# A change to a kernel

A Trainium2 kernel in raw Bass. Each change is traced through the code before it is run; then its result is given, and at the end why.

## The inputs

From the reference program:

~~~python
kernel_name = 'mk_xattn_ffn_d2_seqx_r2_39b8f1'
~~~

The reference program's inputs, by name, type and shape:

~~~text
x: float32 [4, 2048, 512]
ctx_1024: float32 [4, 128, 512]
mask_Bx1xSxS2_bf0: bool [4, 1, 2048, 128]
L0_xattn_Wq: float32 [512, 512]
L0_xattn_bq: float32 [512]
L0_xattn_Wk: float32 [512, 512]
L0_xattn_bk: float32 [512]
L0_xattn_Wv: float32 [512, 512]
L0_xattn_bv: float32 [512]
L0_xattn_Wo: float32 [512, 512]
L0_xattn_bo: float32 [512]
L0_xattn_temperature: float32 [16, 1, 1]
L0_ffn_w1: float32 [2048, 512]
L0_ffn_b1: float32 [2048]
L0_ffn_w2: float32 [512, 2048]
L0_ffn_b2: float32 [512]
L1_xattn_wq_w: float32 [512, 512]
L1_xattn_wq_b: float32 [512]
L1_xattn_wk_w: float32 [512, 512]
L1_xattn_wk_b: float32 [512]
L1_xattn_wv_w: float32 [512, 512]
L1_xattn_wv_b: float32 [512]
L1_xattn_wo_w: float32 [512, 512]
L1_xattn_wo_b: float32 [512]
L1_xattn_ln_g: float32 [512]
L1_xattn_ln_b: float32 [512]
L1_ffn_weight: float32 [512, 512]
L1_ffn_aux_weight1: float32 [512, 512]
L1_ffn_aux_weight2: float32 [512, 512]
L1_ffn_bias: float32 [512]
~~~

## The kernel

This version passes the check below. Parts that the changes do not touch are left out, as marked.

~~~python
import itertools
from contextlib import ExitStack
from typing import NamedTuple
import numpy as np
import concourse.bass as bass
from concourse import mybir
F32, F32R, BF16, U8 = mybir.dt.float32, mybir.dt.float32r, mybir.dt.bfloat16, mybir.dt.uint8
ALU = mybir.AluOpType
ACT = mybir.ActivationFunctionType
AX = mybir.AxisListType.X
RMAX = bass.bass_isa.ReduceOp.max
P = 128
NB, SEQ, D, KEYS = 4, 2048, 512, 128
# ... lines 14 to 16 left out
KC = D // P
FC = F // P
TPG = 4
GPB = SEQ // (TPG * P)
TPB = TPG * GPB
# ... lines 22 to 26 left out
MAGIC = 12582912.0
def f32(ap):
    return ap.bitcast(F32)
# ... lines 30 to 32 left out
    def wait_ge(self, e, i):
        if not isinstance(i, int) or i >= 0:
            e.wait_ge(self.sem, (i + 1) * self.unit)
def row(ap, i):
# ... lines 37 to 39 left out
    return ap[bass.ds(i, 1)].rearrange(f"z a {' '.join(names)} -> (z a) {' '.join(names)}")
def three(e, out, a, b, first, last):
    (ah, al), (bh, bl) = a, b
    e.matmul(out, ah, bh, start=first, stop=False)
    e.matmul(out, ah, bl, start=False, stop=False)
    return e.matmul(out, al, bh, start=False, stop=last)
def cut(i):
    return slice(i * P, i * P + P)
def prepare(nc, A, scr, ident, identb):
    with ExitStack() as ctx:
        def sb(name, shape, dt=F32):
            return ctx.enter_context(nc.sbuf_tensor("p_" + name, shape, dt))
        def ev(name, unit=1):
            return Event(scr["sem"]("p_" + name), unit)
        bank = [ctx.enter_context(nc.psum_tensor(f"p_bank{i}", [P, 512], F32)) for i in range(6)]
        bankb = [ctx.enter_context(nc.psum_tensor(f"p_bankb{i}", [P, 1024], BF16)) for i in range(2)]
        raw = [scr["xb"][1], sb("raw", [P, KC, D]), scr["xb"][0]]
        slot = [scr["wo"], scr["wq"], [sb(f"slot{h}", [P, KC, D], F32R) for h in "hl"]]
        ctxT = [sb(f"ctxT{h}", [P, KC, NB * KEYS], F32R) for h in "hl"]
        t1 = ctxT
        k1 = [sb(f"k1{h}", [P, NB, D], F32R) for h in "hl"]
        v1 = [sb(f"v1{h}", [P, NB, D], F32R) for h in "hl"]
        stage = [sb(f"stage{i}", [P, D]) for i in range(4)]
        outs = [[sb(f"outs{i}{h}", [P, D], F32R) for h in "hl"] for i in range(4)]
        bd = [[[sb(f"bd{i}{c}{h}", [P, P], F32R) for h in "hl"] for c in range(KC)] for i in range(2)]
        bdf = [sb(f"bdf{i}", [P, P]) for i in range(KC)]
# ... lines 66 to 80 stand in the diff
            return A["L0_ffn_w1"][i * D:(i + 1) * D, :].rearrange("(j p) n -> p j n", p=P)
        def w2_rows(i):
# ... lines 83 to 118 stand in the diff
        e_centred, e_share, e_eye = ev("centred"), ev("share"), ev("eye")
        small = [(cols[:, 0, :], A["L0_xattn_bk"].rearrange("(c p) -> p c", p=P)),
# ... lines 121 to 127 stand in the diff
            def product(p, terms, n=D):
                if p >= 6:
                    if kinds[p - 6] == "m":
                        e_copied.wait_ge(e, by_act[p - 6])
                    else:
                        e_gone.wait_ge(e, by_dve[p - 6])
                for i, (a, b) in enumerate(terms):
                    last = three(e, bank[p % 6][:, 0:n], a, b, i == 0, i == len(terms) - 1)
                last.then_inc(*e_prod)
            def turn(q):
                which, i = divmod(q, 4)
                e_quant.wait_ge(e, q)
                e_identb.wait_ge(e, 0)
                for h in range(2):
                    e_turned.wait_ge(e, 2 * (q - 1) + h)
                    for m in (2 * h, 2 * h + 1):
                        for j in range(4):
                            part = qb[q % 3][:, m, cut(j)] if which else qb[q % 3][:, j, cut(m)]
# ... lines 146 to 153 stand in the diff
                e_stlo.wait_ge(e, 12 + b)
                for c in range(KC):
# ... lines 156 to 177 stand in the diff
                for c in range(KC):
                    e_bdl.wait_ge(e, KC * b + c)
# ... lines 180 to 211 stand in the diff
            def chunks():
                for q in range(KC):
                    for n, dst in ((0, ctxT), (1, slot[0])):
                        e_first[n][q].wait_ge(e, 0)
                        e.activation(dst[0][:, q, :], raw[n][:, q, :], ACT.Copy).then_inc(*e_chi)
            def weight(j, p_read):
                i = W_LOAD[j]
                if j == W_CENTRED:
                    e_centred.wait_ge(e, 0)
                else:
                    e_raw[i % ring].wait_ge(e, nth(i))
                e_prod.wait_ge(e, p_read)
                e.activation(slot[W_SLOT[j]][0][:], raw[i % ring][:], ACT.Copy).then_inc(*e_whi)
            def turned(q):
                which, i = divmod(q, 4)
                for h in range(2):
                    e_turn.wait_ge(e, 2 * q + h)
                    if which and h == 0:
                        e_wst[i % 2].wait_ge(e, i // 2 - 1)
                    ms = slice(2 * h, 2 * h + 2)
# ... lines 232 to 238 stand in the diff
                e_prod.wait_ge(e, p)
                e.activation(dst, bank[p % 6][:], ACT.Copy).then_inc(*e_half_hi)
            def blocks(b):
                for c in range(KC):
                    e_gone.wait_ge(e, by_dve[place["bd"][KC * b + c]])
# ... lines 244 to 273 stand in the diff
                else:
                    e_prod.wait_ge(e, place["mb"][b - 1])
                for c in range(KC):
# ... lines 277 to 283 stand in the diff
                    p = place["m"][KC * b + i]
                    e_prod.wait_ge(e, p)
                    if n < 4:
                        e_stlo.wait_ge(e, 12 + n)
                    else:
                        e_mout[n % 4].wait_ge(e, n // 4 - 1)
# ... lines 290 to 306 stand in the diff
        @block.vector
        def _(e):
            steps = [0]
            def chunks():
                for q in range(KC):
                    for n, dst in ((0, ctxT), (1, slot[0])):
                        e_chi.wait_ge(e, 2 * q + n)
                        e.tensor_tensor(dst[1][:, q, :], raw[n][:, q, :], f32(dst[0][:, q, :]), ALU.subtract).then_inc(*e_clo)
            def weight(j):
                i, dst = W_LOAD[j], slot[W_SLOT[j]]
                e_whi.wait_ge(e, j)
                e.tensor_tensor(dst[1][:], raw[i % ring][:], f32(dst[0][:]), ALU.subtract).then_inc(*e_wlo)
# ... lines 319 to 332 stand in the diff
                steps[0] += 1
            def quantise(q):
                which, i = divmod(q, 4)
                r, scale = raw[Q_LOAD[q] % ring], scr["sw2" if which else "sw1"]
                n, lo = (1, i) if which else (4, 4 * i)
                src = r[:].rearrange("p j n -> p (j n)") if which else r[:]
                inv = am[:, 1, lo:lo + n]
                e_raw[Q_LOAD[q] % ring].wait_ge(e, nth(Q_LOAD[q]))
                after(e.tensor_reduce(am[:, 0, lo:lo + n], src, AX, ALU.max, apply_absolute_value=True))
# ... lines 342 to 355 stand in the diff
                e_sthi.wait_ge(e, n - 4)
# ... lines 357 to 363 stand in the diff
                p = place[kind][i]
                e_half_hi.wait_ge(e, n)
                e.tensor_tensor(dst[1], bank[p % 6][:], f32(dst[0]), ALU.subtract).then_inc(*e_gone)
            def blocks(b):
# ... lines 368 to 379 stand in the diff
            e_zeroed.wait_ge(e, 0)
            for j in range(4):
# ... lines 382 to 436 stand in the diff
            for i in range(TPG):
                last = e.bn_stats(st[:, i, :], x0[:, i, :])
            last.then_inc(*e_bn)
# ... lines 440 to 442 left out
            last.then_inc(*e_mv)
            e_mv.wait_ge(e, 0)
            e.tensor_scalar(rs[:, 0:TPG], mv[:, :, 1], LN_EPS, None, ALU.add).then_inc(*e_var)
# ... lines 446 to 454 stand in the diff
            weight(9)
        @block.gpsimd
        def _(e):
            e.memset(ident[:], 0.0).then_inc(*e_zero)
            e_zero.wait_ge(e, 0)
            e.affine_select(out=ident[:], in_=ident[:], compare_op=ALU.not_equal, fill=1.0, base=0, pattern=[[-1, P]],
                            channel_multiplier=1).then_inc(*e_ident)
            e_ident.wait_ge(e, 0)
            e.tensor_copy(identb[:], ident[:]).then_inc(*e_identb)
# ... lines 464 to 469 stand in the diff
            for n in range(8):
                if n >= 4:
                    e_send[n % 4].wait_ge(e, 1)
                low(n, [x[:] for x in outs[n % 4]])
            for b in range(NB):
                low(8 + b, [x[:, b, :] for x in k1])
            for b in range(NB):
                low(12 + b, [x[:, b, :] for x in v1])
            for b in range(NB):
                for i in range(KC):
                    n = (KC + 1) * b + i
                    e_copied.wait_ge(e, KC * b + i)
                    e.tensor_tensor(stage[n % 4][:, cut(i)], stage[n % 4][:, cut(i)], ident[:], ALU.add).then_inc(*e_eye)
# ... lines 483 to 486 left out
        def _(e):
            def load(i):
                r = i % ring
                free = i - ring
                if free in W_LOAD:
                    e_wlo.wait_ge(e, W_LOAD.index(free))
                elif free in Q_LOAD:
                    e_quant.wait_ge(e, Q_LOAD.index(free))
                elif free >= 0:
# ... lines 496 to 502 stand in the diff
                    e.dma_start(scr["kt"][:, h, :, c, :].rearrange("b p n -> p b n"),
                                f32(outs[c][h][:]).rearrange("p (b n) -> p b n", b=NB)).then_inc(*e_send[c])
            def send_v(b):
                e_stlo.wait_ge(e, 4 + b)
                for h in range(2):
                    e.dma_start(scr["v"][b, h], f32(outs[b][h][:])).then_inc(*e_send[b])
            def send_m(b):
                for i in range(KC + 1):
# ... lines 511 to 513 left out
                    else:
                        e_gone.wait_ge(e, by_dve[place["mb"][b]])
                    e.dma_start(scr["m"][b, :, i, :], stage[n % 4][:]).then_inc(*e_mout[n % 4])
            def send_w2(i):
                u = i % 2
                e_turned.wait_ge(e, 2 * (4 + i) + 1)
                e.dma_start(scr["w2_dram"][:, :, cut(i)], wst[u][:].rearrange("p m (j n) -> p (m j) n", j=4)).then_inc(*e_wst[u])
            for q in range(KC):
# ... lines 522 to 554 stand in the diff
            for i in range(KC):
                e_gone.wait_ge(e, by_dve[place["wc"][i]])
                for h in range(2):
                    e.dma_start(scr["wc"][h, :, i, :], f32(outs[i][h][:])).then_inc(*e_send[i])
            for i in range(4):
                e_send[i].wait_ge(e, 5)
# ... lines 561 to 563 left out
            e_raw[20 % ring].wait_ge(e, nth(20))
            e_raw[21 % ring].wait_ge(e, nth(21))
def body_steps(e, fn, before, after, per=TPB):
    for kk in range(-before, per):
        fn(0, kk)
    with e.Fori(1, NB - 1) as b:
        for kk in range(per):
            fn(b, kk)
    for kk in range(per + after):
        fn(NB - 1, kk)
def there(b, off, per=TPB):
    return not isinstance(b, int) or 0 <= b * per + off < NB * per
def attend(nc, A, scr, ident):
    with ExitStack() as ctx:
        def sb(name, shape, dt=F32):
            return ctx.enter_context(nc.sbuf_tensor("a_" + name, shape, dt))
        def ev(name, unit=1):
            return Event(scr["sem"]("a_" + name), unit)
# ... lines 582 to 599 left out
        bq = sb("bq", [P, KC])
# ... lines 601 to 609 left out
        mvb = sb("mvb", [P, TPB, 2])
        mxb, rsb = sb("mxb", [P, TPB]), sb("rsb", [P, TPB])
        e_const, e_b = ev("const"), ev("bias", 16)
# ... lines 613 to 621 left out
        e_pv, e_vl, e_vs, e_chi, e_clo = ev("pv"), ev("vl"), ev("vs"), ev("chi"), ev("clo")
        e_o, e_xo, e_x1, e_bn1, e_st1 = ev("o"), ev("xbo"), ev("x1"), ev("bn1"), ev("stats1")
        e_mk = ev("mxkept")
        e_ve, e_half, e_v1, e_r1 = ev("var"), ev("half"), ev("var1"), ev("rstd1")
# ... lines 626 to 631 stand in the diff
            return idle_bank[kk + XT] if opening(b, kk) else x_bank
        def last_group(w):
            return isinstance(w, int) and w >= NT - 4
# ... lines 635 to 643 left out
        def _(e):
            def xt(b, kk):
                o = kk + XT
                if not there(b, o):
# ... lines 648 to 651 left out
                if there(b, kk + QUERY):
                    e_qlo.wait_ge(e, b * TPB + kk + QUERY)
                elif not opening(b, kk):
                    e_xlo.wait_ge(e, b * TPB + o - 1)
                bank = x_bank_of(b, kk)
                for t in range(TPG):
                    last = e.transpose(bank[:, t * P:t * P + P], xb[g % 2][:, t, k * P:k * P + P], ident[:])
                last.then_inc(*e_xt)
            def scores(b, kk, t):
                if not there(b, kk):
# ... lines 662 to 741 left out
        def _(e):
# ... lines 743 to 751 left out
            def exp(b, kk, t):
# ... lines 753 to 755 left out
                for j in range(4):
                    last = e.activation(pr[:, t, j, :], s_bank[t][:, j * P:j * P + P], ACT.Exp,
                                        bias=nmax[kk % 2][:, t, j:j + 1], accum_out=sums[kk % 2][:, t, j:j + 1])
# ... lines 759 to 806 left out
        def _(e):
# ... lines 808 to 814 left out
            def smax(b, kk, t):
# ... lines 816 to 818 left out
                e.tensor_reduce(nmax[kk % 2][:, t, :], s_bank[t][:].rearrange("p (j n) -> p j n", j=4),
                                           AX, ALU.max, negate=True).then_inc(*e_max)
            def rc(b, kk, t):
                if not there(b, kk):
# ... lines 823 to 825 left out
            def plo(b, kk, slot):
                o, t = tile(b, kk, slot)
                if not there(b, o):
                    return
                e_phi.wait_ge(e, 4 * (b * TPB + o) + t)
                at = slice(t * P, t * P + P)
                e.tensor_tensor(pT[1][:, :, at], pt_bank[t % 2][:].rearrange("p (j n) -> p j n", j=4),
                                           f32(pT[0][:, :, at]), ALU.subtract).then_inc(*e_plo)
            def qlo(b, kk):
                o = kk + QUERY
                if not there(b, o):
# ... lines 837 to 841 left out
                e.scalar_tensor_tensor(out=qT[o % 2][1][:], in0=x_bank[:], scalar=bq[:, c:c + 1],
                                                  in1=f32(qT[o % 2][0][:]), op0=ALU.add, op1=ALU.subtract).then_inc(*e_qlo)
            def vsum(b, kk):
                o = kk - VALUE
                if not there(b, o):
                    return
                u = b * TPB + o
                e_clo.wait_ge(e, u - 1)
                for i in range(2):
                    e_vl.wait_ge(e, 2 * u + i)
                    at = slice(64 * i, 64 * i + 64)
                    e.tensor_tensor(cs[at, :], v_bank[i][at, :], vl[at, :], ALU.add).then_inc(*e_vs)
            def x1(b, kk):
                o = kk - ADD
# ... lines 856 to 864 stand in the diff
                e.tensor_tensor_reduce(out=xr[o % 4][:], in0=out_bank(w)[:], in1=xr[o % 4][:], scale=1.0, scalar=-3.0e38,
                                       op0=ALU.add, op1=ALU.max, accum_out=mxb[:, o % TPB:o % TPB + 1]).then_inc(*e_x1)
            def x1_stats(b, kk):
                o = kk - ADD
                if not there(b, o):
# ... lines 870 to 873 left out
                e_bn1.wait_ge(e, w)
                e.memset(tick[:], 0.0)
                e.bn_aggr(mvb[:, o % TPB, :], st1[:]).then_inc(*e_st1)
# ... lines 877 to 888 stand in the diff
                    return
                g, G = o // 4, b * GPB + o // 4
                if isinstance(G, int) and G == 0:
# ... lines 892 to 901 left out
            def norm(b, kk):
                o = kk + NORM
                if o % 4 or not there(b, o):
# ... lines 905 to 909 left out
                for t in range(TPG):
                    last = e.tensor_scalar(xb[g % 2][:, t, :], xb[g % 2][:, t, :], mv[g % 2][:, t, 0:1],
                                           rs[g % 2][:, t:t + 1], ALU.subtract, ALU.mult)
                last.then_inc(*e_xn)
            def step(b, kk):
# ... lines 915 to 933 left out
                plo(b, kk, 2)
                smax(b, kk, 3)
# ... lines 936 to 942 stand in the diff
            e.memset(eps[:], LN_EPS).then_inc(*e_half)
            e_half.wait_ge(e, 0)
# ... lines 945 to 950 left out
            def prob(b, kk, t):
                if not there(b, kk):
# ... lines 953 to 955 left out
                e.tensor_tensor(p, p, rcp[kk % 2][:, t, :].unsqueeze(2).to_broadcast([P, 4, KEYS]), ALU.mult).then_inc(*e_pn)
            def xbo(b, kk):
                o = kk - WO
                if not there(b, o):
                    return
                e_xr[o % 4].wait_ge(e, b * (TPB // 4) + o // 4)
                e.tensor_tensor(xr[o % 4][:], xr[o % 4][:], bo[:], ALU.add).then_inc(*e_xo)
            def clo(b, kk):
                o = kk - VALUE
                if not there(b, o):
# ... lines 966 to 968 left out
                e.tensor_tensor(cT[g % 2][1][:, c, :], cs[:], f32(cT[g % 2][0][:, c, :]), ALU.subtract).then_inc(*e_clo)
            def rstd(b, kk):
                o = kk + LN_B
                if o % 4 or not there(b, o):
# ... lines 973 to 980 left out
            def rstd1(b, kk):
# ... lines 982 to 998 left out
        def _(e):
            def load(b, kk):
                o = kk + LOAD
                if o % 4 or not there(b, o):
                    return
                g, G = o // 4, b * GPB + o // 4
                if isinstance(G, int) and G < 2:
                    return
                e_xt.wait_ge(e, 4 * (G - 2) + 3)
                e.dma_start(xb[g % 2][:], row(x_g, G)).then_inc(*e_x[g % 2])
# ... lines 1009 to 1019 left out
            def vals(b, kk):
# ... lines 1021 to 1025 left out
                for h in range(2):
                    src = row(scr["v"], B)[h].rearrange("p (c j n) -> p c j n", c=KC, j=4)
                    for j in range(4):
                        at = 64 * (h ^ (j // 2)) + 32 * (j % 2)
# ... lines 1030 to 1055 left out
def rest(nc, A, scr, ident, identb, out):
    with ExitStack() as ctx:
        def sb(name, shape, dt=F32):
            return ctx.enter_context(nc.sbuf_tensor("f_" + name, shape, dt))
        def ev(name, unit=1):
            return Event(scr["sem"]("f_" + name), unit)
# ... lines 1062 to 1072 left out
        w1, w2, wc, rows, hm = (scr[n] for n in ("w1", "w2", "wch", "rows", "hmax"))
        hq = [w1[:].rearrange("p k (f n) -> p (k f) n", n=512),
              room[:, 0:8, :].bitcast(BF16).rearrange("p a (b n) -> p (a b) n", b=2)]
        xn2, xn3, V = ([room[:, i + j, :] for j in range(2)] for i in (8, 10, 12))
        square, row2 = room[:, 14, :], room[:, 15, :]
        RING, HR = 8, 4
# ... lines 1079 to 1083 left out
        ring = sb("ring", [P, RING, D])
        X = [ring[:, i, :] for i in range(RING)]
# ... lines 1086 to 1095 left out
        e_step, e_top, e_all, e_scale, e_bias = ev("step"), ev("top"), ev("all"), ev("scale"), ev("bias")
# ... lines 1097 to 1133 left out
        def _(e):
# ... lines 1135 to 1170 left out
            def turn(w, e_in, e_read, src, bank, e_done):
                if not 0 <= w < NT:
                    return
                e_in.wait_ge(e, w)
                e_read.wait_ge(e, w - 1)
                for k in range(KC):
                    last = e.transpose(bank[:, cut(k)], src[w % 2][:, cut(k)], ident[:])
                last.then_inc(*e_done)
# ... lines 1179 to 1219 left out
        def _(e):
            def relu(u):
# ... lines 1222 to 1225 left out
                for t in range(TPG):
                    at = slice(TPG * u + t, TPG * u + t + 1)
# ... lines 1228 to 1318 left out
        def _(e):
            steps = itertools.count()
            mean, rstd = scr["mean1"], scr["rstd1"]
            def after(ins):
                ins.then_inc(*e_step)
                e_step.wait_ge(e, next(steps))
            def quantise(u):
                if u >= NG:
                    return
                e_relu.wait_ge(e, u - 1)
                e_t.wait_ge(e, 2 * (u - 2) + 1)
                e.tensor_scalar(xn[u % 2][:], xb[u % 2][:], MAGIC, MAGIC, ALU.add, ALU.subtract).then_inc(*e_xn)
# ... lines 1331 to 1350 left out
            def rounded(n):
# ... lines 1352 to 1427 left out
            after(e.tensor_tensor(mx[:], scr["mx1"][:], mean[:], ALU.subtract))
# ... lines 1429 to 1436 left out
            e.scalar_tensor_tensor(out=scr["qb"][:], in0=mean[:], scalar=-1.0, in1=scr["qa"][:],
                                   op0=ALU.mult, op1=ALU.mult).then_inc(*e_scale)
# ... lines 1439 to 1501 left out
        def _(e):
# ... lines 1503 to 1531 left out
            def biased(w):
                if not 0 <= w < NT:
                    return
                e_xn2.wait_ge(e, w)
                e.tensor_tensor(X[w % RING], X[w % RING], rows[:, 1, :], ALU.add).then_inc(*e_xb)
# ... lines 1537 to 1552 left out
        def _(e):
# ... lines 1554 to 1561 left out
            def keep(u, s):
                if u == group(0) or 4 * (NG - 1 - u) + s in AT_HAND:
                    return
                e_mx.wait_ge(e, PAIRS * u + 2 * s + 1)
                e.dma_start(scr["hidden"][4 * u + s], hf[s][:]).then_inc(*e_keep[s])
# ... lines 1567 to 1582 left out
            def load(w):
                if not 0 <= w < NT:
                    return
                e_out[w % RING].wait_ge(e, w // RING - 1)
                if 4 <= w < 8:
                    e_hq.wait_ge(e, 1)
                e.dma_start(X[w % RING], scr["x1"][TPG * group(w // 4) + w % 4]).then_inc(*e_x[w % RING])
# ... lines 1590 to 1633 left out
def program(nc, A, out):
    def dram(name, shape, dt=F32):
        return nc.dram_tensor(name, shape, dt).ap()
    with ExitStack() as ctx:
        def sb(name, shape, dt=F32):
            return ctx.enter_context(nc.sbuf_tensor(name, shape, dt))
        scr = {"sem": lambda name: nc.alloc_semaphore(name=name)}
# ... lines 1641 to 1647 left out
        scr["mean1"], scr["rstd1"], scr["mx1"] = (sb(n, [P, NT]) for n in ("mean1", "rstd1", "mx1"))
        ident, identb = sb("ident", [P, P]), sb("identb", [P, P], BF16)
        scr["w1"] = sb("w1", [P, KC, F], BF16)
        with ExitStack() as early:
            for name in ("wq", "wo"):
                scr[name] = [early.enter_context(nc.sbuf_tensor(f"{name}{h}", [P, KC, D], F32R)) for h in "hl"]
            scr["xb"] = [early.enter_context(nc.sbuf_tensor(f"xb{i}", [P, TPG, D], F32)) for i in range(2)]
# ... lines 1655 to 1663 left out
        scr["rows"] = sb("rows", [P, 3, D])
# ... lines 1665 to 1689 left out
~~~

## The check

Each version is built for the chip and then run in the instruction-level simulator with its race detector on. The run must end, and the outputs must be finite and agree with the reference within bounds. A version can fail by a data race, a semaphore race, a deadlock, NaN or inf, wrong values, a read of memory that it has not written, or a refusal by the build. The simulator fills memory that was never written with NaN and refuses most reads of bytes that still belong to an earlier tile. The race detector takes semaphore waits and drains, with what follows from them, as order. Queue order serves between TensorE's matmuls and transposes, except in the row-tile case below; on another engine it does not order a compute instruction's write after an earlier compute instruction's read, whatever the distance. It also counts as data races, when nothing orders them, two engines on one PSUM bank and 32-partition quadrant, reads included; two matmuls from different row tiles of one tiling mode into one bank and quadrant; and two Pool instructions in which different Q7 cores both read or both write the same 16 partitions, the cores being counted from each operand's start partition. A wait on an engine's compute instruction covers its earlier compute instructions. Most reads of SBUF or PSUM bytes last written under another tensor's name are refused, padding included.

## Change 1, to the kernel above

~~~diff
--- before.py
+++ after.py
@@ -66,15 +66,14 @@
         diag = sb("diag", [P, P])
         cols = sb("cols", [P, 4, KC])
         bqrep = [sb(f"bqrep{h}", [P, KC, P], F32R) for h in "hl"]
-        bqf = sb("bqf", [P, KC, P])
+        dg = sb("dg", [P, KC, P])
         rows = sb("rows", [P, 3, D])
         qb = [sb(f"qb{i}", [P, 4, D], BF16) for i in range(3)]
         wst = [sb(f"wst{i}", [P, 4, D], BF16) for i in range(2)]
         am = sb("am", [P, 2, FC])
-        means, share = sb("means", [P, KC + 1]), sb("share", [P, 1])
+        means, share, whole = sb("means", [P, KC + 1]), sb("share", [P, 1]), sb("whole", [P, 1])
         ones = sb("ones", [P, P])
         st, mv, rs = sb("st", [P, TPG, 6]), sb("mv", [P, TPG, 2]), sb("rs", [P, 2 * TPG])
-        dg = bqf
         def plain(name):
             return A[name].rearrange("(c p) n -> p c n", p=P)
         def w1_rows(i):
@@ -83,36 +82,36 @@
             return A["L0_ffn_w2"][i * P:(i + 1) * P, :].rearrange("p (j n) -> p j n", j=4)
         x_rows = A["x"].rearrange("b (g p t) d -> (b g) p t d", p=P, t=TPG)
         ring = len(raw)
-        order = [plain("ctxT"), plain("WkT0"), plain("WvT0"), plain("WkT1"), w1_rows(0), plain("WvT1"), w1_rows(1),
-                 plain("WoT1"), plain("Wq1"), w1_rows(2), w1_rows(3), w2_rows(0), w2_rows(1), w2_rows(2), plain("A1T"),
-                 plain("A2"), w2_rows(3), plain("WT"), plain("WqT0"), plain("WoT0"), x_rows[0], x_rows[1]]
-        W_LOAD, W_SLOT = (2, 3, 5, 7, 8, 14, 15, 17, 18, 19), (1, 2, 0, 1, 2, 0, 1, 2, 1, 0)
-        W_CENTRED = W_LOAD.index(7)
-        Q_LOAD = (4, 6, 9, 10, 11, 12, 13, 16)
+        order = [plain("ctxT"), plain("WkT0"), plain("WvT0"), plain("WkT1"), plain("WvT1"), w1_rows(0), plain("WoT1"),
+                 plain("Wq1"), w1_rows(1), w1_rows(2), w1_rows(3), w2_rows(0), w2_rows(1), w2_rows(2), plain("A1T"),
+                 w2_rows(3), plain("A2"), plain("WT"), plain("WqT0"), plain("WoT0"), x_rows[0], x_rows[1]]
+        W_LOAD, W_SLOT = (2, 3, 4, 6, 7, 14, 16, 17, 18, 19), (1, 2, 0, 1, 2, 0, 1, 2, 1, 0)
+        W_CENTRED = W_LOAD.index(6)
+        Q_LOAD = (5, 8, 9, 10, 11, 12, 13, 15)
         def nth(i):
             return i // ring - (i % ring < 2)
-        kinds = ["K"] * KC + ["V"] * NB + ["k1"] * NB + ["v1"] * NB + ["bd"] * KC
+        kinds = ["K"] * KC + ["V"] * NB + ["k1"] * NB + ["v1"] * (NB - 1) + ["bd"] * KC + ["v1"]
         for b in range(NB):
             kinds += ["t1"] * KC + ["bd"] * KC * (b + 1 < NB) + ["m"] * KC + ["mb"]
-        kinds += ["t"] * KC + ["wc"] * 2 + ["row"] + ["wc"] * 2
+        kinds += ["t"] * KC + ["row"] + ["wc"] * KC
         place = {}
         for p, kind in enumerate(kinds):
             place.setdefault(kind, []).append(p)
         by_act = [sum(k == "m" for k in kinds[:p + 1]) - 1 for p in range(len(kinds))]
         by_dve = [sum(k != "m" for k in kinds[:p + 1]) - 1 for p in range(len(kinds))]
         e_first, e_raw = [[ev(f"first{i}{q}", 16) for q in range(KC)] for i in range(2)], [ev(f"raw{i}", 16) for i in range(ring)]
-        e_small, e_rows = ev("small", 16), ev("rows", 16)
+        e_small, e_rows, e_row3 = ev("small", 16), ev("rows", 16), ev("row3", 16)
         e_zero, e_ident, e_identb, e_ones, e_half, e_diag, e_zeroed = (
             ev(n) for n in ("zero", "ident", "identb", "ones", "half", "diag", "zeroed"))
         e_chi, e_clo, e_whi, e_wlo = ev("chunkhi"), ev("chunklo"), ev("weighthi"), ev("weightlo")
         e_rc, e_scale = ev("temprcp"), ev("tempscale")
-        e_bqf, e_bqh, e_bql = ev("bq"), ev("bqhi"), ev("bqlo")
+        e_bqh, e_bql = ev("bqhi"), ev("bqlo")
         e_prod, e_gone, e_copied = ev("product"), ev("bankread"), ev("bankcopied")
         e_sthi, e_stlo = ev("stagehi"), ev("stagelo")
         e_send = [ev(f"send{i}", 16) for i in range(4)]
         e_bdh, e_bdl = ev("bdhi"), ev("bdlo")
         e_half_hi = ev("halvehi")
-        e_step, e_quant = ev("quantstep"), ev("quantised")
+        e_step, e_round, e_quant, e_whole = ev("quantstep"), ev("rounded"), ev("quantised"), ev("whole")
         e_turn, e_turned = ev("turn"), ev("turned")
         e_wst, e_mout = [ev(f"w2out{i}", 16) for i in range(2)], [ev(f"mout{i}", 16) for i in range(4)]
         e_bn, e_mv, e_var, e_rstd, e_dg = ev("bn"), ev("mv"), ev("var"), ev("rstd"), ev("diagonal")
@@ -121,7 +120,7 @@
                  (cols[:, 1, :], A["temp"].rearrange("(c p) -> p c", p=P)),
                  (cols[:, 3, :], A["L1_xattn_wq_b"].rearrange("(c p) -> p c", p=P))]
         ROWS = ("L0_xattn_bv", "L1_xattn_wk_b", "L1_xattn_wv_b", "L1_xattn_wo_b")
-        TURNS, PARTS = ((1,), (2,), (3, 4), (5, 6)), ((1,), (2, 3), (4, 5), (6,))
+        PARTS, AHEAD, BEHIND = ((1, 2), (3, 4), (5, 6), (7,)), (0, 2, 4, 6), (1, 3, 5, None)
         block = ctx.enter_context(nc.Block())
         @block.tensor
         def _(e):
@@ -146,8 +145,8 @@
                             at = (m % 2) * D + j * P
                             last = e.transpose(bankb[h][:, at:at + P], part, identb[:])
                     last.then_inc(*e_turn)
-            def rows_of(kind, s):
-                for b in range(NB):
+            def rows_of(kind, s, bs=range(NB)):
+                for b in bs:
                     product(place[kind][b], [([x[:, q, cut(b)] for x in ctxT], [x[:, q, :] for x in slot[s]])
                                              for q in range(KC)])
             def blocks(b):
@@ -156,22 +155,21 @@
                     lo = min(c * P, D - 2 * P)
                     product(place["bd"][KC * b + c], [([x[:, b, cut(c)] for x in v1], [x[:, b, lo:lo + 2 * P] for x in k1])],
                             2 * P)
-            for c in range(KC):
-                p = place["K"][c]
-                for q in range(KC):
-                    if c == 0:
-                        e_clo.wait_ge(e, 2 * q + 1)
-                    last = three(e, bank[p % 6][:], [x[:, q, cut(c)] for x in slot[0]], [x[:, q, :] for x in ctxT],
+            for q in range(KC):
+                e_clo.wait_ge(e, 2 * q + 1)
+                for c in range(KC):
+                    last = three(e, bank[place["K"][c]][:], [x[:, q, cut(c)] for x in slot[0]], [x[:, q, :] for x in ctxT],
                                  q == 0, q == KC - 1)
-                last.then_inc(*e_prod)
+                    if q == KC - 1:
+                        last.then_inc(*e_prod)
             e_wlo.wait_ge(e, 0)
             rows_of("V", 1)
             e_wlo.wait_ge(e, 1)
             rows_of("k1", 2)
             e_wlo.wait_ge(e, 2)
-            rows_of("v1", 0)
+            rows_of("v1", 0, range(NB - 1))
             blocks(0)
-            turn(0)
+            rows_of("v1", 0, (NB - 1,))
             for b in range(NB):
                 if b == 0:
                     e_wlo.wait_ge(e, 3)
@@ -180,32 +178,33 @@
                     product(place["t1"][KC * b + c], [([x[:] for x in bd[b % 2][c]], [x[:, c, :] for x in slot[1]])])
                 if b + 1 < NB:
                     blocks(b + 1)
+                turn(AHEAD[b])
                 if b == 0:
                     e_wlo.wait_ge(e, 4)
-                    e_bql.wait_ge(e, 0)
                 e_gone.wait_ge(e, by_dve[place["t1"][KC * b + KC - 1]])
                 for i in range(KC):
                     product(place["m"][KC * b + i], [([x[:, c, cut(i)] for x in slot[2]], [x[:, c, :] for x in t1])
                                                      for c in range(KC)])
+                if b == 0:
+                    e_bql.wait_ge(e, 0)
                 product(place["mb"][b], [([x[:, c, :] for x in bqrep], [x[:, c, :] for x in t1]) for c in range(KC)])
-                for q in TURNS[b]:
-                    turn(q)
+                if b + 1 < NB:
+                    turn(BEHIND[b])
             e_wlo.wait_ge(e, 6)
             for i in range(KC):
                 product(place["t"][i], [([x[:, q, cut(i)] for x in slot[0]], [x[:, q, :] for x in slot[1]])
                                         for q in range(KC)])
+            turn(7)
+            p = place["row"][0]
+            e_ones.wait_ge(e, 0)
+            e_dg.wait_ge(e, 0)
+            e_gone.wait_ge(e, by_dve[p - 6])
+            for c in range(KC):
+                last = e.matmul(bank[p % 6][:, cut(c)], ones[:], dg[:, c, :], start=True, stop=True)
+            last.then_inc(*e_prod)
             e_wlo.wait_ge(e, 7)
             e_gone.wait_ge(e, by_dve[place["t"][KC - 1]])
             for i in range(KC):
-                if i == 2:
-                    turn(7)
-                    p = place["row"][0]
-                    e_ones.wait_ge(e, 0)
-                    e_dg.wait_ge(e, 0)
-                    e_gone.wait_ge(e, by_dve[p - 6])
-                    for c in range(KC):
-                        last = e.matmul(bank[p % 6][:, cut(c)], ones[:], dg[:, c, :], start=True, stop=True)
-                    last.then_inc(*e_prod)
                 product(place["wc"][i], [([x[:, q, cut(i)] for x in slot[2]], [x[:, q, :] for x in t1]) for q in range(KC)])
         @block.scalar
         def _(e):
@@ -232,7 +231,7 @@
                     dst = wst[i % 2][:, ms, :] if which else scr["w1"][:, ms, i * D:(i + 1) * D]
                     e.activation(dst, bankb[h][:].rearrange("p (m n) -> p m n", m=2), ACT.Copy).then_inc(*e_turned)
             def staged(n, dst):
-                e_gone.wait_ge(e, n)
+                e_gone.wait_ge(e, by_dve[place[("K", "V", "k1", "v1")[n // 4]][n % 4]])
                 e.activation(dst, stage[n % 4][:], ACT.Copy).then_inc(*e_sthi)
             def halve(kind, n, dst):
                 p = place[kind][n]
@@ -244,30 +243,36 @@
                     if c == 0 and b >= 2:
                         e_prod.wait_ge(e, place["t1"][KC * (b - 1) - 1])
                     e.activation(bd[b % 2][c][0][:], bdf[c][:], ACT.Copy).then_inc(*e_bdh)
+            def quantised(q):
+                e_round.wait_ge(e, q)
+                e_turn.wait_ge(e, 2 * (q - 3) + 1)
+                e.activation(qb[q % 3][:], raw[Q_LOAD[q] % ring][:], ACT.Identity, bias=whole[:]).then_inc(*e_quant)
             chunks()
-            with nc.allow_non_contiguous_dma(reason="few small vectors"):
-                for o, i in small:
-                    e.dma_start(o, i).then_inc(*e_small)
             weight(0, -1)
+            weight(1, -1)
             for c in range(KC):
-                staged(c, outs[c % 4][0][:])
-            e_bqf.wait_ge(e, 0)
-            e.activation(bqrep[0][:], bqf[:], ACT.Copy).then_inc(*e_bqh)
-            weight(1, -1)
-            for b in range(NB):
+                staged(c, outs[c][0][:])
+            weight(2, place["K"][-1])
+            for b in range(2):
                 e_send[b].wait_ge(e, 1)
                 staged(4 + b, outs[b][0][:])
-            weight(2, place["K"][-1])
-            for b in range(NB):
+            e_whole.wait_ge(e, 0)
+            quantised(0)
+            for b in range(2, NB):
+                e_send[b].wait_ge(e, 1)
+                staged(4 + b, outs[b][0][:])
+            for b in range(2):
                 staged(8 + b, k1[0][:, b, :])
             weight(3, place["V"][-1])
-            for b in range(2):
-                staged(12 + b, v1[0][:, b, :])
+            for b in range(2, NB):
+                staged(8 + b, k1[0][:, b, :])
             weight(4, place["k1"][-1])
-            for b in range(2, NB):
+            for b in range(NB - 1):
                 staged(12 + b, v1[0][:, b, :])
             blocks(0)
-            turned(0)
+            staged(12 + NB - 1, v1[0][:, NB - 1, :])
+            e_small.wait_ge(e, len(small) - 1)
+            e.activation(bqrep[0][:], cols[:, 3, :].unsqueeze(2).to_broadcast([P, KC, P]), ACT.Copy).then_inc(*e_bqh)
             for b in range(NB):
                 if b == 0:
                     e_prod.wait_ge(e, place["v1"][-1])
@@ -277,7 +282,8 @@
                     halve("t1", KC * b + c, t1[0][:, c, :])
                 if b + 1 < NB:
                     blocks(b + 1)
-                else:
+                turned(AHEAD[b])
+                if b + 1 == NB:
                     weight(5, place["v1"][-1])
                 for i in range(KC):
                     n = (KC + 1) * b + i
@@ -290,17 +296,18 @@
                     if n == 0:
                         e_share.wait_ge(e, 0)
                     e.activation(stage[n % 4][:], bank[p % 6][:], ACT.Identity, bias=share[:]).then_inc(*e_copied)
-                if b + 1 == NB:
-                    weight(6, place["t1"][-1])
-                for q in TURNS[b]:
-                    turned(q)
+                    if i in (0, 2) and i // 2 < len(PARTS[b]):
+                        quantised(PARTS[b][i // 2])
+                    if i == 2 and b + 1 == NB:
+                        weight(6, place["t1"][-1])
+                if b + 1 < NB:
+                    turned(BEHIND[b])
             weight(7, place["mb"][-1])
             for i in range(KC):
                 halve("t", i, t1[0][:, i, :])
+            turned(7)
             weight(8, place["t"][-1])
             for i in range(KC):
-                if i == 2:
-                    turned(7)
                 e_send[i].wait_ge(e, 3)
                 halve("wc", i, outs[i][0][:])
             weight(9, place["t"][-1])
@@ -319,14 +326,17 @@
             def centre(i):
                 r = raw[i % ring]
                 e_raw[i % ring].wait_ge(e, nth(i))
-                e_rows.wait_ge(e, 3)
-                e.tensor_reduce(means[:, 0:KC], r[:], AX, ALU.add)
-                after(e.tensor_reduce(means[:, KC:KC + 1], rows[:, 0, :], AX, ALU.add))
-                after(e.tensor_scalar(means[:], means[:], -1.0 / D, None, ALU.mult))
-                e.tensor_scalar(rows[:, 0, :], rows[:, 0, :], means[:, KC:KC + 1], None, ALU.add)
+                after(e.tensor_reduce(means[:, 0:KC], r[:], AX, ALU.add))
+                after(e.tensor_scalar(means[:, 0:KC], means[:, 0:KC], -1.0 / D, None, ALU.mult))
                 for c in range(KC):
                     last = e.tensor_scalar(r[:, c, :], r[:, c, :], means[:, c:c + 1], None, ALU.add)
                 last.then_inc(*e_centred)
+            def centre_row():
+                e_row3.wait_ge(e, 0)
+                mean = means[:, KC:KC + 1]
+                after(e.tensor_reduce(mean, rows[:, 0, :], AX, ALU.add))
+                after(e.tensor_scalar(mean, mean, -1.0 / D, None, ALU.mult))
+                after(e.tensor_scalar(rows[:, 0, :], rows[:, 0, :], mean, None, ALU.add))
             def after(ins):
                 ins.then_inc(*e_step)
                 e_step.wait_ge(e, steps[0])
@@ -342,14 +352,11 @@
                 after(e.tensor_scalar(scale[:, lo:lo + n], am[:, 0, lo:lo + n], Q_EPS, 1.0 / 127.0, ALU.max, ALU.mult))
                 after(e.reciprocal(inv, scale[:, lo:lo + n]))
                 if which:
-                    after(e.tensor_scalar(r[:], r[:], inv, MAGIC, ALU.mult, ALU.add))
+                    e.tensor_scalar(r[:], r[:], inv, MAGIC, ALU.mult, ALU.add).then_inc(*e_round)
                 else:
-                    for j in range(3):
-                        e.tensor_scalar(r[:, j, :], r[:, j, :], am[:, 1, lo + j:lo + j + 1], MAGIC, ALU.mult, ALU.add)
-                    after(e.tensor_scalar(r[:, 3, :], r[:, 3, :], am[:, 1, lo + 3:lo + 4], MAGIC, ALU.mult, ALU.add))
-                after(e.tensor_scalar(r[:], r[:], MAGIC - 128.0, MAGIC + 127.0, ALU.max, ALU.min))
-                e_turn.wait_ge(e, 2 * (q - 3) + 1)
-                e.tensor_scalar(qb[q % 3][:], r[:], MAGIC, None, ALU.subtract).then_inc(*e_quant)
+                    for j in range(4):
+                        last = e.tensor_scalar(r[:, j, :], r[:, j, :], am[:, 1, lo + j:lo + j + 1], MAGIC, ALU.mult, ALU.add)
+                    last.then_inc(*e_round)
             def evacuated(kind, i, n, fn):
                 p = place[kind][i]
                 e_prod.wait_ge(e, p)
@@ -357,7 +364,7 @@
                 e_stlo.wait_ge(e, n - 4)
                 fn(stage[n % 4][:], bank[p % 6][:]).then_inc(*e_gone)
             def biased(kind, bias, n, bs=range(NB)):
-                e_rows.wait_ge(e, bias)
+                e_rows.wait_ge(e, 2)
                 for b in bs:
                     evacuated(kind, b, n + b, lambda o, i: e.tensor_tensor(o, i, rows[:, bias, :], ALU.add))
             def halve(kind, i, n, dst):
@@ -368,12 +375,13 @@
                 for c in range(KC):
                     p = place["bd"][KC * b + c]
                     at = c * P - min(c * P, D - 2 * P)
-                    dst = bd[b % 2][c]
                     e_prod.wait_ge(e, p)
                     e_diag.wait_ge(e, 0)
                     e_bdl.wait_ge(e, KC * (b - 1) + c)
                     e.scalar_tensor_tensor(out=bdf[c][:], in0=bank[p % 6][:, at:at + P], scalar=1.0 / DK, in1=diag[:],
                                            op0=ALU.mult, op1=ALU.mult).then_inc(*e_gone)
+                for c in range(KC):
+                    dst = bd[b % 2][c]
                     e_bdh.wait_ge(e, KC * b + c)
                     e.tensor_tensor(dst[1][:], bdf[c][:], f32(dst[0][:]), ALU.subtract).then_inc(*e_bdl)
             e.memset(diag[:], 0.0).then_inc(*e_zeroed)
@@ -382,55 +390,58 @@
                 last = e.memset(diag[32 * j:32 * j + 32, 32 * j:32 * j + 32], 1.0)
             last.then_inc(*e_diag)
             chunks()
+            weight(0)
+            weight(1)
             e_small.wait_ge(e, len(small) - 1)
             e.reciprocal(cols[:, 2, :], cols[:, 1, :]).then_inc(*e_rc)
             e_rc.wait_ge(e, 0)
             e.tensor_scalar(cols[:, 2, :], cols[:, 2, :], SCALE, None, ALU.mult).then_inc(*e_scale)
             e_scale.wait_ge(e, 0)
             for c in range(KC):
-                if c == 2:
-                    weight(0)
                 evacuated("K", c, c, lambda o, i, c=c: e.tensor_scalar(o, i, cols[:, 0, c:c + 1], cols[:, 2, c:c + 1],
                                                                        ALU.add, ALU.mult))
-            e.tensor_copy(bqf[:], cols[:, 3, :].unsqueeze(2).to_broadcast([P, KC, P])).then_inc(*e_bqf)
-            e_bqh.wait_ge(e, 0)
-            e.tensor_tensor(bqrep[1][:], bqf[:], f32(bqrep[0][:]), ALU.subtract).then_inc(*e_bql)
-            weight(1)
+            weight(2)
+            biased("V", 0, 4, (0, 1))
             quantise(0)
-            biased("V", 0, 4)
-            weight(2)
+            biased("V", 0, 4, (2, 3))
             biased("k1", 1, 8, (0, 1))
             centre(W_LOAD[W_CENTRED])
             biased("k1", 1, 8, (2, 3))
             weight(3)
             biased("v1", 2, 12, (0, 1))
             weight(4)
-            biased("v1", 2, 12, (2, 3))
+            biased("v1", 2, 12, (2,))
             blocks(0)
+            biased("v1", 2, 12, (3,))
             for b in range(NB):
                 for c in range(KC):
                     halve("t1", KC * b + c, KC * b + c, [x[:, c, :] for x in t1])
                 if b + 1 < NB:
                     blocks(b + 1)
-                else:
+                for i, q in enumerate(PARTS[b]):
+                    quantise(q)
+                    if b == 0 and i == 0:
+                        e_bqh.wait_ge(e, 0)
+                        e.tensor_tensor(bqrep[1][:], cols[:, 3, :].unsqueeze(2).to_broadcast([P, KC, P]), f32(bqrep[0][:]),
+                                        ALU.subtract).then_inc(*e_bql)
+                        centre_row()
+                if b + 1 == NB:
                     weight(5)
-                for q in PARTS[b]:
-                    quantise(q)
-                if b + 1 == NB:
+                    e_ident.wait_ge(e, 0)
+                    for c in range(KC):
+                        last = e.tensor_scalar(dg[:, c, :], ident[:], scr["sw2"][:, c:c + 1], None, ALU.mult)
+                    last.then_inc(*e_dg)
                     weight(6)
                 n, p = (KC + 1) * b + KC, place["mb"][b]
                 e_prod.wait_ge(e, p)
                 e_mout[n % 4].wait_ge(e, n // 4 - 1)
-                e_centred.wait_ge(e, 0)
                 e.tensor_tensor(stage[n % 4][:], bank[p % 6][:], rows[:, 0, :], ALU.add).then_inc(*e_gone)
             weight(7)
             for i in range(KC):
                 halve("t", i, 16 + i, [x[:, i, :] for x in t1])
-            quantise(7)
-            e_ident.wait_ge(e, 0)
-            for c in range(KC):
-                last = e.tensor_scalar(dg[:, c, :], ident[:], scr["sw2"][:, c:c + 1], None, ALU.mult)
-            last.then_inc(*e_dg)
+            p = place["row"][0]
+            e_prod.wait_ge(e, p)
+            e.tensor_copy(scr["sw2row"][:], bank[p % 6][:]).then_inc(*e_gone)
             weight(8)
             x0 = raw[20 % ring]
             e_raw[20 % ring].wait_ge(e, nth(20))
@@ -446,9 +457,6 @@
             for i in range(KC):
                 halve("wc", i, 20 + i, [x[:] for x in outs[i]])
                 if i == 1:
-                    p = place["row"][0]
-                    e_prod.wait_ge(e, p)
-                    e.tensor_copy(scr["sw2row"][:], bank[p % 6][:]).then_inc(*e_gone)
                     e_rstd.wait_ge(e, 0)
                     for t in range(TPG):
                         e.tensor_scalar(x0[:, t, :], x0[:, t, :], mv[:, t, 0:1], rs[:, t:t + 1], ALU.subtract, ALU.mult)
@@ -464,6 +472,7 @@
             e.memset(ones[:], 1.0).then_inc(*e_ones)
             e.memset(rs[:, TPG:2 * TPG], -0.5).then_inc(*e_half)
             e.memset(share[:], -1.0 / D).then_inc(*e_share)
+            e.memset(whole[:], -MAGIC).then_inc(*e_whole)
             def low(n, dst):
                 e_sthi.wait_ge(e, n)
                 e.tensor_tensor(dst[1], stage[n % 4][:], f32(dst[0]), ALU.subtract).then_inc(*e_stlo)
@@ -496,7 +505,7 @@
                     e_clo.wait_ge(e, 2 * (KC - 1) + free)
                 e.dma_start(raw[r][:], order[i]).then_inc(*e_raw[r])
             def bias_row(i):
-                e.dma_start(rows[:, i % 3, :], A[ROWS[i]].rearrange("(a n) -> a n", a=1).to_broadcast([P, D])).then_inc(*e_rows)
+                e.dma_start(rows[:, i % 3, :], A[ROWS[i]].rearrange("(a n) -> a n", a=1).to_broadcast([P, D])).then_inc(*(e_rows if i < 3 else e_row3))
             def send_k(c):
                 e_stlo.wait_ge(e, c)
                 for h in range(2):
@@ -522,33 +531,40 @@
                 for i in range(2):
                     e.dma_start(raw[i][:, q, :], order[i][:, q, :]).then_inc(*e_first[i][q])
             load(2)
+            with nc.allow_non_contiguous_dma(reason="few small vectors"):
+                for o, i in small:
+                    e.dma_start(o, i).then_inc(*e_small)
             load(3)
+            load(4)
             for i in range(3):
                 bias_row(i)
-            load(4)
             load(5)
+            load(6)
             for c in range(KC):
                 send_k(c)
-            load(6)
             load(7)
-            for b in range(NB):
-                send_v(b)
+            send_v(0)
+            send_v(1)
+            load(8)
+            send_v(2)
+            send_v(3)
             bias_row(3)
-            for i in (8, 9, 10, 11):
-                load(i)
+            load(9)
+            load(10)
             send_m(0)
+            load(11)
             load(12)
             send_m(1)
             load(13)
             load(14)
+            send_w2(0)
             send_m(2)
             load(15)
-            send_w2(0)
             load(16)
+            send_w2(1)
             load(17)
+            send_w2(2)
             send_m(3)
-            send_w2(1)
-            send_w2(2)
             for i in (18, 19, 20, 21):
                 load(i)
             send_w2(3)
@@ -626,6 +642,7 @@
         x_g = A["x"].rearrange("b (g p t) d -> (b g) p t d", p=P, t=TPG)
         LOAD, LN_A, LN_B, NORM, XT, QUERY = 10, 8, 7, 6, 5, 1
         VALUE, WO, ADD, STORE = 1, 5, 6, 7
+        HALF = TPB // 2
         def opening(b, kk):
             return isinstance(b, int) and b == 0 and kk + XT < 4
         def x_bank_of(b, kk):
@@ -856,9 +873,10 @@
                 if not there(b, o):
                     return
                 w = b * TPB + o
-                if o % TPB == 0 and there(b, o - 1):
-                    keep(b, o - TPB)
-                    e_mk.wait_ge(e, b + o // TPB - 1)
+                if o % HALF == 0 and there(b, o - TPB):
+                    e_mk.wait_ge(e, b * 2 + o // HALF - 2)
+                if o % HALF == 2 and there(b, o - 2 - HALF):
+                    keep(b, o - 2 - HALF)
                 e_o.wait_ge(e, w)
                 e_xo.wait_ge(e, w)
                 e.memset(tick[:], 0.0)
@@ -877,12 +895,12 @@
                 e_st1.wait_ge(e, w)
                 e.tensor_scalar(rsb[:, o % TPB:o % TPB + 1], mvb[:, o % TPB, 1:2], LN_EPS, None, ALU.add).then_inc(*e_v1)
             def keep(b, off):
-                at = b * TPB + off
-                e_st1.wait_ge(e, at + TPB - 1)
-                e.tensor_copy(scr["mean1"][:, bass.ds(at, TPB)], mvb[:, :, 0])
-                e_r1.wait_ge(e, at + TPB - 1)
-                e.tensor_copy(scr["rstd1"][:, bass.ds(at, TPB)], rsb[:])
-                e.tensor_copy(scr["mx1"][:, bass.ds(at, TPB)], mxb[:]).then_inc(*e_mk)
+                at, s = b * TPB + off, slice(off % TPB, off % TPB + HALF)
+                e_st1.wait_ge(e, at + HALF - 1)
+                e.tensor_copy(scr["mean1"][:, bass.ds(at, HALF)], mvb[:, s, 0])
+                e_r1.wait_ge(e, at + HALF - 1)
+                e.tensor_copy(scr["rstd1"][:, bass.ds(at, HALF)], rsb[:, s])
+                e.tensor_copy(scr["mx1"][:, bass.ds(at, HALF)], mxb[:, s]).then_inc(*e_mk)
             def stats(b, kk, ahead, tiles, group):
                 o = kk + ahead
                 if o % 4 or not there(b, o):
@@ -936,7 +954,7 @@
                 plo(b, kk, 3)
                 x1_stats(b, kk)
             body_steps(e, step, LOAD, STORE)
-            keep(NB - 1, 0)
+            keep(NB - 1, HALF)
         @block.gpsimd
         def _(e):
             e.memset(half[:], -0.5)
~~~

### Trace

1. The diff, hunk by hunk.
 - Buffers: `dg` becomes its own tensor, `bqf` goes, and `whole` is added.
 - `order`, `W_LOAD`, `Q_LOAD` and `W_CENTRED` are renumbered. `kinds` moves one "v1" behind the first "bd" and "row" in front of "wc". `e_row3`, `e_round` and `e_whole` are added.
 - Tensor: K runs q-outer over four banks, the last v1 follows `blocks(0)`, turns are placed by `AHEAD`/`BEHIND`, and the row product sits right after `turn(7)`.
 - Scalar: new `quantised`, new `staged` index, bqrep written from `cols`, small DMAs removed.
 - Vector: `centre_row` split off, clamp removed, `blocks` in two loops, `dg` and row copy earlier.
 - Pool: memset of `whole`. Sync: small DMAs and a new load/send order.
 - attend: `keep` works on halves of `mvb`, `rsb`, `mxb`.

2. Product numbers, with KC = NB = 4.
 - K 0-3, V 4-7, k1 8-11, v1 12-14, bd 15-18, last v1 19.
 - b=0: t1 20-23, bd 24-27, m 28-31, mb 32. b=1: t1 33-36, bd 37-40, m 41-44, mb 45.
 - b=2: t1 46-49, bd 50-53, m 54-57, mb 58. b=3: t1 59-62, m 63-66, mb 67.
 - Then t 68-71, row 72, wc 73-76.
 Vector increments `e_gone` in the order K, V, k1, v1 0-2, bd, v1 3, ..., t, row, wc, which is the order that `by_dve` counts. `staged(15, ...)` looks up `place["v1"][3]` = 19, the right product.

3. K phase: banks 0-3 are held open together by q. Each group has a bank of its own, so a start flag clears only its own bits. The increments come at q == 3 for c = 0..3, matching products 0-3. Closed.

4. Ring of three. `load(5)` waits wlo 0, `load(6)` wlo 1, `load(7)` wlo 2, `load(8)` quant 0, `load(9)` wlo 3, `load(10)` wlo 4, loads 11-16 quant 1-6, `load(17)` wlo 5, `load(18)` quant 7, `load(19)` wlo 6. `e_quant` is now raised by the Scalar read of `raw`, itself behind `e_round`, so a reload follows both users. Each index agrees with `W_LOAD` and `Q_LOAD`.

5. Can the Sync order hang? `load(8)` needs quant 0. Scalar runs `quantised(0)` after staged 4 and 5, whose K sends precede `load(8)`, while Vector's `quantise(0)` needs only `load(5)`. `send_w2(0)` stands before `send_m(2)` and needs `turned(4)`, which Scalar runs ahead of the m copies of b=2. Vector's mb at n=14 needs stage 2's send of n=10, issued after that. For b=3, `load(17)` needs wlo 5, which Vector reaches after `quantise(7)` on `load(15)`, and n=19 needs the send of n=15 in `send_m(3)`. No cycle appears.

6. Rounding: Vector leaves MAGIC + integer, and Scalar adds `whole` = -MAGIC, which is exact in fp32. Before the first read stands `e_whole.wait_ge(e, 0)`. The magnitude after scaling is about 127, so the clamp took nothing away. `qb[q % 3]` is rewritten only after `e_turn` 2*(q-3)+1: for q=7 that is turn(4), run in b=2. Closed.

7. `rows[:, 0, :]`: `bias_row(3)` is issued after `send_v(3)`, which waits stlo 7, and that follows Vector's V 3 evacuation. `centre_row` waits `e_row3` and waits for each step through `after`. The first three rows wait for all 48 counts, so no partial count is relied on. `cols` is waited for by `e_small` on both readers.

8. bd: Vector's second loop waits `e_bdh`, and Scalar waits `e_gone` for each bdf. Vector's v1 3 comes after that loop, and Scalar's staged 15 comes after its `blocks(0)`. Scalar's staged 14 waits v1 2, evacuated before bd. No cycle here either.

9. The row product moved, so who last read its bank? p = 72, bank[72 % 6] = bank[0]. Bank 0 was last filled by product 66. In the numbering of step 2, 66 is the last "m" of b=3. Its reader is Scalar: `e.activation(stage[n % 4][:], bank[p % 6][:], ACT.Identity, bias=share[:]).then_inc(*e_copied)` with n=18. `product` distinguishes the two readers: `if kinds[p - 6] == "m": e_copied.wait_ge(e, by_act[p - 6])`. The hand-written row code does not; it says `e_gone.wait_ge(e, by_dve[p - 6])`. `by_dve[66]` counts non-m products up to 66, so it names t1 product 62, a Vector read of bank 2. That says nothing of the Scalar copy out of bank 0. In the earlier order row was product 74, and 74 - 6 = 68 was a "t" evacuated by Vector, so the wait was right there.

10. Does some other Tensor wait cover that copy (the sixteenth, e_copied index 15)?
 - t products: 68 waits 62 by `e_gone`; 69, 70 and 71 wait `e_copied` for 63, 64 and 65, so index 14 at most.
 - `e_wlo.wait_ge(e, 6)`: Scalar's `weight(6)` runs at `if i == 2 and b + 1 == NB`, before the i=3 copy.
 - `turn(7)`: `e_quant` 7 comes from `quantised(7)` at i=0; `e_turned` 12 and 13 come from `turned(6)`, ahead of the m loop.
 - `e_dg`: Vector writes `dg` after `weight(5)`, before `weight(6)`, with no wait on the i=3 copy.
 - `e_ones`: Pool, at the start.
 - mb 67 waits product 61.
 - Waits that would cover it, such as the one on t halves (Scalar halves t after m), stand behind the row: `e_gone.wait_ge(e, by_dve[place["t"][KC - 1]])`.
 So the four matmuls into bank 0, partitions 0-127, have no order after Scalar's read of bank 0. The Trainium skill's PSUM page says two engines on one bank and quadrant collide and must be guarded by a semaphore. The time spent in t makes an overlap unlikely, but nothing orders the pair.

11. The row's reader: Vector waits `e_prod` 72 and copies, and `e_gone` follows in kind order. Product 78 does not exist, so nothing reuses the bank. Those sides hold.

12. attend, HALF = 8: `keep` runs at o%8 == 2, over the half ended two tiles earlier. At b=1, o=0 the wait is e_mk 0, the first half of b=0, kept at tile 10. At o=8 it is index 1, kept at o=2. The final `keep(NB - 1, HALF)` covers tiles 56-63. Sound.

13. Weighing: loads, sends, quantise and halves hold, and no deadlock or unwritten read was found. The fault is the row product's wait on the wrong semaphore, leaving bank 0's Scalar read of product 66 unordered with the Tensor write of product 72. It is missing on every schedule, so the race detector is expected to report a data race in prepare.

Verdict before the run: it fails with a data race (chance of passing: 5 in 100).

### Result

The version failed with a data race.

~~~text
PsumBankConflict: PSUM bank conflict (core 0): PE WRITE(p_bank0) and the earlier Activation READ(p_bank0) both use PSUM bank 0, partitions 0-31, and nothing orders them: the earlier instruction is Activation instruction #102 and engine PE is only synchronized with Activation instructions through #101.
Prior Instruction I-1192 : ACT Activation wait:S[p_mout2]>=64 out=[dt.float32@p_stage2_set:[[512, 128], [1, 512]]] in=[dt.float32@p_bank0_set:[[512, 128], [1, 512]], dt.float32@p_share_set:[[1, 128], [1, 1]], 1, 0] func=ActivationFunctionType.Identity  update:S[p_bankcopied]++1
Current Instruction I-890 :  PE Matmult wait:S[p_bankread]>=51 out=[dt.float32@p_bank0_set:[[512, 128], [1, 128]]] in=[dt.float32@p_dg_set:[[512, 128], [1, 128]], dt.float32@p_ones_set:[[128, 128], [1, 128]]] start_tensor_calc=True stop_tensor_calc=True tile_size=(128, 128) tile_position=(0, 0) 
~~~

## Trying a fix

Step 9 found this: Activation #102 is its n=18 copy of product 66, covered by `e_copied` index 15. The Matmult is row product 72, whose `S[p_bankread]>=51` is `by_dve[66]` = 50 plus one. The repair can name `by_act[66]` = 15 on `e_copied`.

~~~diff
--- before.py
+++ after.py
@@ -199,5 +199,5 @@
             e_ones.wait_ge(e, 0)
             e_dg.wait_ge(e, 0)
-            e_gone.wait_ge(e, by_dve[p - 6])
+            e_copied.wait_ge(e, by_act[p - 6])
             for c in range(KC):
                 last = e.matmul(bank[p % 6][:, cut(c)], ones[:], dg[:, c, :], start=True, stop=True)
~~~

The row matmuls now wait for the sixteenth Scalar copy, the last reader of bank 0. That copy needs product 66 and the stage 2 send of n=14 in `send_m(2)`, neither of which waits for the row, so no cycle arises. Products 73 to 76 reuse banks read by Vector, and `product` picks their waits. The remaining risk is a second fault in left-out lines or in the halves of `keep`, hidden until now. Chance of passing: 86 in 100.

The patched version passed the check.

The run confirms the cure: the row matmuls now wait for the Scalar copy that last reads bank 0, and with one line changed the check passes. No order beyond that is added. What goes is only the overlap of the row with that copy; the rest of the change stands. The other printed bank waits showed no like slip. The patched version was not run on a chip.

## Why change 1 failed

The deciding rule is in the check: two engines on one PSUM bank and quadrant need order, reads included. The Trainium skill's PSUM page says the chip does not arbitrate and colliding reads mostly return wrong data; whether timing ever brings the copy of product 66 and the row to overlap was not tried on a chip.

The trace in hindsight. Steps 9 and 10 decided the case and hold: the first found which engine reads the row's bank, the second that no other Tensor wait covers that read. The failing run settles that pair only, since it stopped there. The closings of steps 5 and 12 rest on the patched version, which keeps those lines and passed.

To carry over. When products move in a rotating PSUM order, recompute for each hand-written bank wait which product last held its bank and which engine reads that one, and check that this wait, or another that comes before the write, orders the write after that read.
